# A change to a kernel

A Trainium2 kernel in raw Bass. Each change is traced through the code before it is run; then its result is given, and at the end why.

## The inputs

The reference program's inputs, by name, type and shape:

~~~text
x: float32 [8, 256, 256]
ctx_1024: float32 [8, 256, 256]
g_xattn: float32 [2]
g_ffn: float32 [2]
L0_xattn_ln_l_w: float32 [256]
L0_xattn_ln_l_b: float32 [256]
L0_xattn_ln_c_w: float32 [256]
L0_xattn_ln_c_b: float32 [256]
L0_xattn_Wq: float32 [256, 1024]
L0_xattn_Wkv: float32 [256, 2048]
L0_xattn_Wo: float32 [1024, 256]
L0_xattn_bo: float32 [256]
L0_ffn_wg: float32 [32, 256]
L0_ffn_w1: float32 [32, 256, 256]
L0_ffn_w2: float32 [32, 256, 256]
L0_ffn_w3: float32 [32, 256, 256]
L0_ffn_sw1: float32 [256, 256]
L0_ffn_sw2: float32 [256, 256]
L0_ffn_sw3: float32 [256, 256]
L1_xattn_Wq: float32 [256, 256]
L1_xattn_bq: float32 [256]
L1_xattn_Wk: float32 [256, 256]
L1_xattn_bk: float32 [256]
L1_xattn_Wv: float32 [256, 256]
L1_xattn_bv: float32 [256]
L1_xattn_Wo: float32 [256, 256]
L1_xattn_bo: float32 [256]
L1_xattn_rel: float32 [16, 65]
L1_ffn_weight: float32 [256, 256]
~~~

## The kernel

This version passes the check below. Parts that the changes do not touch are left out, as marked.

~~~python
from contextlib import ExitStack
import numpy as np
import concourse.bass as bass
from concourse import mybir
P = 128
ALU = mybir.AluOpType
ACT = mybir.ActivationFunctionType
F32 = mybir.dt.float32
F32R = mybir.dt.float32r
U32 = mybir.dt.uint32
AX = mybir.AxisListType
EPS = 1e-5
# ... lines 13 to 16 left out
def flamingo_kernel(
    nc: bass.Bass,
    x, ctx_in, g_xattn, g_ffn,
# ... lines 20 to 23 left out
):
    B, S, D = x.shape
# ... lines 26 to 28 left out
    E, F = wg.shape[0], w1.shape[2]
    K, G, LG = 4, 8, 4
    N = B * S
    NT = N // P
    T = S // P
    C = D // P
    CAP = int(1.25 * N * K / E)
    H1 = rel.shape[0]
    DK = D // H1
# ... lines 38 to 42 left out
    scratch_xe = nc.dram_tensor("scratch_xe", [E * CAP, D], F32, kind="Internal").ap()
    scratch_oe = nc.dram_tensor("scratch_oe", [E * CAP, D], F32, kind="Internal").ap()
    with stack as keep:
        def alloc(where):
            def sb(name, shape, dt=F32):
                return where.enter_context(nc.sbuf_tensor(name, shape, dt))
            return sb
        sb = alloc(keep)
# ... lines 51 to 56 left out
        row_index = sb("row_index", [P, NT, K], U32)
        row_weight = sb("row_weight", [P, NT, K])
        area = sb("area", [P, AREA])[:]
        carve = carver(area)
        xfT_all = carve([P, C, N])
        s1, s3, s2 = carve([P, C, D]), carve([P, C, D]), carve([P, C, D])
        shared_loaded = keep.enter_context(nc.semaphore("shared_loaded"))
        router = Router(nc, keep, locals())
        xattn0(nc, keep, locals())
        l1_parts = {n: [sb(f"l1_{n}_{part}", [P, C, D], F32R) for part in ("hi", "lo")] for n in ("wq", "wk", "wv", "wo")}
        swT = sb("swT", [P, C, D], F32R)
        sel = {n: [sb(f"sel{n}_{part}", [P, 4, 2, 4, DK], F32R) for part in ("hi", "lo")] for n in ("q", "k")}
        b_cols = sb("b_cols", [P, 2, C])
        b_neg = sb("b_neg", [P, C])
# ... lines 71 to 76 stand in the diff
    def sb(n, shape, dt=F32):
        return phase.enter_context(nc.sbuf_tensor(f"{name}_{n}", shape, dt))
    def ps(n, shape, dt=F32):
        return phase.enter_context(nc.psum_tensor(f"{name}_{n}", shape, dt))
    def sem(n):
        return keep.enter_context(nc.semaphore(f"{name}_{n}"))
    return sb, ps, sem
def carver(area):
    used = [0]
    def carve(shape, dt=F32):
        size = int(np.prod(shape[1:]))
        part = area[:, used[0]:used[0] + size]
        used[0] += size + size % 2
        assert used[0] <= AREA, used
        if dt != F32:
            part = part.bitcast(dt)
        if len(shape) == 2:
            return part
        dims = "abc"[:len(shape) - 1]
        return part.rearrange(f"p ({' '.join(dims)}) -> p {' '.join(dims)}", **dict(zip(dims, shape[1:])))
    return carve
class Ordered:
    def __init__(self, engine, sem, per_round):
        self.engine, self.sem, self.per_round = engine, sem, per_round
        self.base, self.count = 0, 0
    def start(self, rnd, done=0):
        self.base, self.count = rnd * self.per_round, done
# ... lines 104 to 108 left out
class Router:
    def __init__(self, nc, keep, env):
        E, K, G, LG, T, C, D, S = (env[k] for k in ("E", "K", "G", "LG", "T", "C", "D", "S"))
        self.nc, self.env = nc, env
        own_sb, _, sem = make_tools(nc, keep, keep, "r")
        carve = env["carve"]
        def sb(name, shape, dt=F32):
            return carve(shape, dt)
# ... lines 117 to 119 left out
        self.before = sb("before", [P, P])
# ... lines 121 to 159 left out
        self.turned = sem("turned")
# ... lines 161 to 174 left out
        self.E, self.K, self.G, self.LG, self.T, self.C, self.S = E, K, G, LG, T, C, S
# ... lines 176 to 181 left out
    def rows(self, b, t):
# ... lines 183 to 188 left out
    def wait_sent(self, eng, b, p):
        eng.wait_ge(self.scattered[p], 8 * self.T * self.K * (b - p) + 16 * self.T * self.K)
    def moments_of(self, b):
        nc, T = self.nc, self.T
# ... lines 193 to 196 left out
        self.dve.sem_inc(self.seen, 1)
        for t in range(T):
            nc.vector.bn_aggr(self.moments[:, t, :], self.stats[:, t, :]).then_inc(self.moments_ready, 1)
    def normalise(self, b, p):
        nc, T = self.nc, self.T
        self.dve.wait_ge(self.rstd_ready, b + 1)
        for t in range(T):
            nc.vector.tensor_scalar(self.xf[p][:, t, :], self.rows(b, t),
                                    self.moments[:, t, 0:1], self.rstd[:, t:t + 1], ALU.subtract, ALU.mult).then_inc(self.xf_ready, 1)
    def shift(self, b, logits, freed=None):
        nc, T, E = self.nc, self.T, self.E
# ... lines 208 to 211 left out
        nc.vector.tensor_tensor(self.logits[:], raw, self.neg_max[:].unsqueeze(2).to_broadcast([P, T, E]), ALU.add).then_inc(self.shifted_ready, 1)
        if freed is not None:
            self.dve.wait_ge(self.shifted_ready, b + 1)
            self.dve.sem_inc(freed, 1)
    def groups(self, b):
        nc, T, E, G, LG = self.nc, self.T, self.E, self.G, self.LG
# ... lines 218 to 222 left out
        self.dve.sem_inc(self.seen, 1)
# ... lines 224 to 226 left out
        self.dve.sem_inc(self.seen, 1)
# ... lines 228 to 234 left out
    def experts(self, b):
        nc, T, E, K, G = self.nc, self.T, self.E, self.K, self.G
# ... lines 237 to 242 left out
        self.dve.sem_inc(self.seen, 1)
# ... lines 244 to 246 left out
        self.dve.sem_inc(self.seen, 1)
# ... lines 248 to 256 left out
        self.dve.sem_inc(self.chosen_ready, 1)
    def index(self, b, p, places, freed=None):
        nc, T, E, K, CAP = self.nc, self.T, self.E, self.K, self.CAP
        row_index, row_weight = self.env["row_index"], self.env["row_weight"]
        spread = [P, T, K, E]
        self.own.done(nc.vector.tensor_reduce(self.wsum[:], self.etop[:, :, 0:K], AX.X, ALU.add))
        self.dve.wait_ge(self.places_ready, b + 1)
        self.step(nc.vector.tensor_tensor(self.epos[:], self.ehot[:], places.rearrange("p (t e) -> p t e", e=E).unsqueeze(2).to_broadcast(spread), ALU.mult))
        self.dve.sem_inc(self.places_used, 1)
        if freed is not None:
            self.dve.sem_inc(freed, 1)
        self.own.done(nc.vector.tensor_scalar(self.wsum[:], self.wsum[:], 1e-9, None, ALU.add))
        self.own.done(nc.vector.tensor_copy(self.earlier[:, 0, :], self.earlier[:, T, :]))
        self.step(nc.vector.tensor_reduce(self.pos[:], self.epos[:], AX.X, ALU.add))
        self.own.done(nc.vector.reciprocal(self.rwsum[:], self.wsum[:]))
        self.own.done(nc.vector.tensor_scalar(self.fits[:], self.pos[:], float(CAP), None, ALU.is_lt))
        self.step(nc.vector.scalar_tensor_tensor(out=self.dest[:], in0=self.eidx_f[:], scalar=float(CAP), in1=self.pos[:], op0=ALU.mult, op1=ALU.add))
        self.own.done(nc.vector.tensor_tensor(self.kept[:], self.dest[:], self.fits[:], ALU.mult))
        self.own.done(nc.vector.tensor_tensor(self.weight[:], self.etop[:, :, 0:K], self.rwsum[:].unsqueeze(2).to_broadcast([P, T, K]), ALU.mult))
        self.step(nc.vector.tensor_scalar(self.away[:], self.fits[:], -FAR, FAR, ALU.mult, ALU.add))
        nc.vector.tensor_tensor(self.send_index[p][:], self.kept[:], self.away[:], ALU.add).then_inc(self.index_ready, 1)
        self.own.done(nc.vector.tensor_tensor(row_weight[:, bass.ds(T * b, T), :], self.weight[:], self.fits[:], ALU.mult))
        self.own.done(nc.vector.tensor_copy(row_index[:, bass.ds(T * b, T), :], self.kept[:]))
        assert self.own.count == ROUTE_STEPS
# ... lines 281 to 289 left out
    def rstds(self, pool, b, p):
        nc, T, eps, neg_half = self.nc, self.T, self.env["eps"], self.env["neg_half"]
        pool.wait_ge(self.moments_ready, T * (b + 1))
        nc.gpsimd.tensor_tensor(self.var_eps[:], self.moments[:, :, 1], eps[:, 0:T], ALU.add).then_inc(self.own_pool, 1)
# ... lines 294 to 332 left out
        T = self.T
        self.nc.tensor.matmul(places, self.before[:], self.chosen[:].rearrange("p t e -> p (t e)"), start=True, stop=False)
        self.nc.tensor.matmul(places, self.ones[:], self.earlier[:, 0:T, :].rearrange("p t e -> p (t e)"), start=False, stop=True).then_inc(self.places_ready, 1)
def xattn0(nc, keep, env):
    x, ctx_in, g_xattn, g_ffn = env["x"], env["ctx_in"], env["g_xattn"], env["g_ffn"]
# ... lines 338 to 342 left out
    B, D, INNER, T, C, PAIRS, D0, H0 = (env[k] for k in ("B", "D", "INNER", "T", "C", "PAIRS", "D0", "H0"))
    H1, WIDTH, E, CAP, router, wg = (env[k] for k in ("H1", "WIDTH", "E", "CAP", "router", "wg"))
    sw1, sw2, sw3, s1, s2, s3, shared_loaded = (env[k] for k in ("sw1", "sw2", "sw3", "s1", "s2", "s3", "shared_loaded"))
    S = T * P
# ... lines 347 to 351 left out
    with ExitStack() as phase:
        sb, ps, sem = make_tools(nc, phase, keep, "a")
# ... lines 354 to 361 left out
        cin = [sb(f"cin{i}", [P, T, D]) for i in range(2)]
# ... lines 363 to 368 left out
        turned = sb("turned", [P, C, S])
# ... lines 370 to 383 left out
        ZR = 2
# ... lines 385 to 408 left out
        xb_ready = sem("xb_ready")
# ... lines 410 to 415 left out
        xn_ready = sem("xn_ready")
        ready = {n: sem(f"{n}_in_bank") for n in ("ctx", "lat", "projection", "late")}
# ... lines 418 to 421 left out
        scores_ready = sem("scores_ready")
# ... lines 423 to 431 left out
        USES = (("ctx", 1, 0), ("lat", 1, 0), ("k0", 1, 0), ("fold", -1, 1), ("q0", 1, 1), ("r0", -1, 2), ("r1", -1, 2), ("k1", 1, 2),
# ... lines 433 to 436 left out
        FIRST = ("ctx", "lat", "q0", "k0", "q1", "k1", "q2", "k2", "q3", "k3", "v0", "v1", "v2", "v3")
# ... lines 438 to 441 left out
        for i, use in enumerate([(n, 0) for n in FIRST] + [u for b in range(B) for j in range(PAIRS) for u in uses_at(b, j)] + [(n, LAST) for n in LATE]):
            where[use] = (i % 2, i // 2)
        nth = {}
# ... lines 445 to 454 left out
        def _(sp):
            def load(b):
                p = b % 2
                sp.dma_start(x_all[:, T * b:T * (b + 1), :], x_rows[b]).then_inc(inputs_loaded[p], 16)
                sp.dma_start(cin[p][:], c_rows[b]).then_inc(inputs_loaded[p], 16)
# ... lines 460 to 475 left out
            for b in range(B):
# ... lines 477 to 480 left out
                if b == 0:
                    sp.wait_ge(rel_stored, 16)
                    sp.wait_ge(consts_ready, 3)
                    for j in range(ZERO_DMAS):
                        rows = scratch_xe[j * P * ZR:(j + 1) * P * ZR, :]
# ... lines 486 to 532 left out
        def _(dve):
# ... lines 534 to 571 left out
            def take(name, b):
                k, _ = where[name, b]
                bank = ps_work[:, k, :]
                if name in ("ctx", "lat"):
                    dve.wait_ge(front_hi, 2 * b + ("ctx", "lat").index(name) + 1)
                    hi, lo = turned2[name]
                    nc.vector.tensor_tensor(lo[:], turned[:], hi[:].bitcast(F32), ALU.subtract).then_inc(front_lo, 1)
                elif name == "fold":
                    dve.wait_ge(ready["late"], nth[name, b])
                    nc.vector.reciprocal(rinv, bank[0:H0, 0:S]).then_inc(bank_free[k], 1)
                    wait_emptied(dve, name, b)
                    nc.vector.tensor_copy(rinv2[0], rinv).then_inc(rinv_ready, 1)
                    dve.wait_ge(rinv_ready, 2 * b + 1)
                    nc.vector.tensor_tensor(rinv2[1], rinv, rinv2[0].bitcast(F32), ALU.subtract).then_inc(rinv_ready, 1)
                elif name[0] == "r":
                    n = int(name[1])
                    dve.wait_ge(ready["late"], nth[name, b])
                    o = (oT_late[:] if n == 3 else oT_own[b % 2][:, 2 * n:2 * n + 2, :]).rearrange("p m s -> p (m s)")
                    nc.vector.tensor_tensor(o, o, bank, ALU.mult).then_inc(bank_free[k], 1)
                elif name[0] == "y":
                    t = int(name[1])
                    dve.wait_ge(ready["late"], nth[name, b])
                    dve.wait_ge(xb_ready, b + 1)
                    nc.vector.scalar_tensor_tensor(x_all[:, T * b + t, :], bank[:, 0:D], tgates[:, 0:1], x_all[:, T * b + t, :],
                                                   ALU.mult, ALU.add).then_inc(bank_free[k], 1)
                    if t == T - 1:
                        wait_emptied(dve, "y0", b)
                        wait_emptied(dve, "y1", b)
                        dve.sem_inc(x_updated, 1)
                elif name == "places":
                    router.index(b, b % 2, bank[:, 0:T * E], bank_free[k])
                elif name == "logits":
                    router.shift(b, bank[:, 0:T * E], bank_free[k])
# ... lines 605 to 670 left out
        def _(act):
            def take(name, b):
                k, _ = where[name, b]
                bank = ps_work[:, k, :]
                if name in ("ctx", "lat"):
                    n = ("ctx", "lat").index(name)
                    act.wait_ge(ready[name], b + 1)
                    act.wait_ge(front_lo, 2 * b + n)
                    for c in range(C):
                        nc.scalar.activation(turned[:, c, :], bank[:, c * S:(c + 1) * S], ACT.Identity,
                                             bias=affine[:, 3 - 2 * n, c:c + 1], scale=affine[:, 2 - 2 * n, c:c + 1]).then_inc(turned_out, 1)
                    act.wait_ge(turned_out, C * (2 * b + n + 1))
                    act.sem_inc(bank_free[k], 1)
                    nc.scalar.copy(turned2[name][0][:], turned[:]).then_inc(front_hi, 1)
                elif name[0] in "qk":
                    act.wait_ge(ready["projection"], nth[name, b])
                    m = 2 * int(name[1])
                    nc.scalar.copy(qkT[name[0]][b % 2][:, m:m + 2, :].rearrange("p m s -> p (m s)"), bank).then_inc(bank_free[k], 1)
                elif name[0] == "v":
                    act.wait_ge(ready["projection"], nth[name, b])
                    t, half = divmod(int(name[1]), 2)
                    hs = H0 // 2
                    nc.scalar.copy(v_heads[b % 2][:, t, half * hs:(half + 1) * hs, :], bank.rearrange("p (h d) -> p h d", d=D0)).then_inc(bank_free[k], 1)
                elif name == "xf":
                    router.take_turned(act, b, bank)
                    act.wait_ge(router.xfT_ready, b + 1)
                    act.sem_inc(bank_free[k], 1)
            def exp(g):
                act.wait_ge(scores_ready, g + 1)
# ... lines 700 to 737 left out
        def _(pe):
# ... lines 739 to 742 left out
            def use(name, b):
# ... lines 744 to 746 left out
                if name in ("ctx", "lat"):
                    rows = {"ctx": cn, "lat": xn}[name]
                    pe.wait_ge({"ctx": cn_ready, "lat": xn_ready}[name], T * (b + 1))
# ... lines 750 to 752 left out
                    ins.then_inc(ready[name], 1)
                elif name[0] in "qk" and name[1:]:
                    src, w = {"q": ("lat", w2[0]), "k": ("ctx", w2[1])}[name[0]]
                    pe.wait_ge(front_lo, 2 * b + ("ctx", "lat").index(src) + 1)
# ... lines 757 to 763 left out
                    ins.then_inc(ready["projection"], 1)
                elif name[0] == "v":
# ... lines 766 to 772 left out
                    ins.then_inc(ready["projection"], 1)
                elif name == "fold":
                    pe.wait_ge(o_out, OUTS * (b + 1))
                    nc.tensor.matmul(bank[0:H0, 0:S], fold[:].rearrange("p j h -> p (j h)"), sums, start=True, stop=True).then_inc(ready["late"], 1)
                elif name[0] == "r":
# ... lines 778 to 783 left out
                    ins.then_inc(ready["late"], 1)
                elif name[0] == "y":
# ... lines 786 to 794 left out
                    ins.then_inc(ready["late"], 1)
# ... lines 796 to 801 left out
            def scores(b, j):
# ... lines 803 to 808 left out
                for h in range(2):
                    rows = slice(h * D0, (h + 1) * D0)
# ... lines 811 to 813 left out
                ins.then_inc(scores_ready, 1)
# ... lines 815 to 849 left out
            for name in FIRST:
                use(name, 0)
# ... lines 852 to 857 left out
            for name in LATE:
                use(name, LAST)
def moe(nc, keep, env):
# ... lines 861 to 864 left out
    E, CAP, NT, D, F, C = (env[k] for k in ("E", "CAP", "NT", "D", "F", "C"))
# ... lines 866 to 875 left out
    with ExitStack() as phase:
        sb, ps, sem = make_tools(nc, phase, keep, "m")
# ... lines 878 to 880 left out
        T = NT // env["B"]
# ... lines 882 to 909 left out
        sign_ready = sem("sign_ready")
        sign_turned = sem("sign_turned")
        swT_ready = sem("swT_ready")
# ... lines 913 to 919 stand in the diff
        sh_gated = sem("sh_gated")
        z_ready = sem("z_ready")
        z_out = sem("z_out")
# ... lines 923 to 947 left out
        block = phase.enter_context(nc.Block())
        @block.sync
        def _(sp):
# ... lines 951 to 955 left out
            def load_xe(e, p):
                for lo, hi, rows in tails:
                    src = scratch_xe[bass.ds(e * CAP + lo * P, (hi - lo) * rows)].rearrange("(c p) d -> p c d", p=rows)
                    sp.dma_start(xe[p][0:rows, lo:hi, :], src).then_inc(xe_loaded[p], 16)
# ... lines 960 to 965 stand in the diff
                sp.dma_start(d, r.partition_broadcast(P)).then_inc(l1_loaded, 16)
            for n, r in enumerate((bq1, bk1)):
                sp.dma_start(b_cols[:, n, :], r.rearrange("(c p) -> p c", p=P), allow_slow_non_contiguous=True).then_inc(l1_loaded, 16)
# ... lines 969 to 990 left out
        def _(pool):
# ... lines 992 to 998 left out
            def split_w2(e, p):
                pool.wait_ge(w2_loaded[p], 8 * (e - p) + 16)
                pool.wait_ge(o_ready, 2 * max(e - 1, 0) if isinstance(e, int) else 2 * (e - 1))
                pool.sem_inc(router.seen, 1)
# ... lines 1003 to 1022 left out
        def _(dve):
# ... lines 1024 to 1033 left out
            def layer1_weights():
                dve.wait_ge(l1_loaded, 16 * 9)
                nc.vector.tensor_scalar(l1_rows["wq"][:], l1_rows["wq"][:], -SCALE1, None, ALU.mult).then_inc(own_dve, 1)
                nc.vector.tensor_scalar(b_neg[:], b_cols[:, 0, :], -SCALE1, None, ALU.mult).then_inc(lo_ready, 1)
                nc.vector.tensor_scalar(bo1_g[:], bo1_row, tgates[:, 1:2], None, ALU.mult).then_inc(lo_ready, 1)
# ... lines 1039 to 1050 left out
            def add_shared(g):
                for half in range(2):
# ... lines 1053 to 1055 left out
                    nc.vector.scalar_tensor_tensor(out=at, in0=ps_out[:, half, :], scalar=tgates[:, 2:3], in1=at,
                                                   op0=ALU.mult, op1=ALU.add).then_inc(z_out, 1)
            def shared_a(g):
# ... lines 1059 to 1061 left out
                for m in range(FC):
                    nc.vector.scalar_tensor_tensor(out=act_a[:, m, :], in0=act_t[:, m, :], scalar=1.0, in1=ps_h[:, 0, m, :],
                                                   op0=ALU.add, op1=ALU.mult).then_inc(sh_a, 1)
            def shared_gated(g):
                dve.wait_ge(sh_a, FC * (g + 1))
                dve.wait_ge(sh_ready, 2 * g + 2)
                for m in range(FC):
                    nc.vector.scalar_tensor_tensor(out=gated[:, m, :], in0=act_a[:, m, :], scalar=0.5, in1=ps_h[:, 1, m, :],
                                                   op0=ALU.mult, op1=ALU.mult).then_inc(sh_gated, 1)
# ... lines 1071 to 1091 left out
            def gate(e):
                dve.wait_ge(tanh_ready, e + 1)
                dve.wait_ge(gated_lo, e)
                for m in range(FC):
                    nc.vector.scalar_tensor_tensor(out=e_a[:, m, :], in0=e_tanh[:, m, :], scalar=1.0, in1=ps_h[:, 0, m, 0:CAP],
                                                   op0=ALU.add, op1=ALU.mult).then_inc(a_ready, 1)
                dve.wait_ge(a_ready, FC * (e + 1))
                dve.wait_ge(h_ready, 2 * e + 2)
                for m in range(FC):
                    nc.vector.scalar_tensor_tensor(out=e_gated[:, m, :], in0=e_a[:, m, :], scalar=0.5, in1=ps_h[:, 1, m, 0:CAP],
                                                   op0=ALU.mult, op1=ALU.mult).then_inc(gated_ready, 1)
# ... lines 1103 to 1118 left out
        def _(act):
# ... lines 1120 to 1146 left out
            def put_outputs(e, p):
                for n, (lo, hi, rows) in enumerate(tails):
                    act.wait_ge(o_ready, 2 * e + n + 1)
                    if n == 0:
                        act.wait_ge(stored[p], 16 * (e - p))
                    nc.scalar.copy(oe[p][0:rows, lo:hi, :], ps_out[0:rows, n, 0:(hi - lo) * D].rearrange("p (c d) -> p c d", d=D)).then_inc(oe_ready, 1)
                for n, (lo, hi, rows) in enumerate(tails):
                    act.wait_ge(oe_ready, 2 * e + n + 1)
                    dst = scratch_oe[bass.ds(e * CAP + lo * P, (hi - lo) * rows)].rearrange("(c p) d -> p c d", p=rows)
                    act.dma_start(dst, oe[p][0:rows, lo:hi, :]).then_inc(stored[p], 16)
            def expert(e, p, inputs=True, weights=True):
# ... lines 1158 to 1161 left out
                if not (isinstance(e, int) and e == 0):
                    put_outputs(e - 1, 1 - p)
                if weights:
                    high_weights(e + 2, p)
# ... lines 1166 to 1173 stand in the diff
                pe.wait_ge((sh_a, sh_gated)[w], FC * g)
                for m in range(FC):
                    for c in range(C):
                        ins = nc.tensor.matmul(ps_h[:, w, m, :], (s1, s3)[w][:, c, m * P:(m + 1) * P], xfT[:, c, g * GS:(g + 1) * GS],
# ... lines 1178 to 1213 left out
            def turn(e, p):
                pe.wait_ge(xe_loaded[p], 16 * (e - p) + 32)
                pe.wait_ge(xeT_lo, e)
                for c in range(C):
                    for chunk in range(3):
                        rows = min(P, CAP - chunk * P)
                        ins = nc.tensor.transpose(ps_turn[:, c, chunk * P:chunk * P + rows],
                                                  xe[p][0:rows, chunk, c * P:(c + 1) * P], ident[0:rows, 0:rows])
# ... lines 1222 to 1237 left out
            def output(e, p):
                pe.wait_ge(w2_lo, e + 1)
                pe.wait_ge(gated_lo, e + 1)
                for n, (lo, hi, rows) in enumerate(tails):
                    pe.wait_ge(oe_ready, 2 * e)
                    for chunk in range(lo, hi):
                        for m in range(FC):
                            ins = product(ps_out[0:rows, n, (chunk - lo) * D:(chunk - lo + 1) * D],
                                          [a[:, m, chunk * P:chunk * P + rows] for a in gated2[p]], [a[:, m, :] for a in w2_2[p]],
# ... lines 1247 to 1266 left out
def xattn1(nc, keep, env):
    ctx_in, out = env["ctx_in"], env["out"]
    w2, swT, sel, b_cols, b_neg, bv_row, bo_g = (env[k] for k in ("l1_parts", "swT", "sel", "b_cols", "b_neg", "bv_row", "bo1_g"))
    x_all, ident, neg_half, eps, tgates, rel_bias = (env[k] for k in ("x_all", "ident", "neg_half", "eps", "tgates", "rel_bias"))
    row_index, row_weight, scratch_oe = env["row_index"], env["row_weight"], env["scratch_oe"]
    B, T, C, D, K, DK = (env[k] for k in ("B", "T", "C", "D", "K", "DK"))
    H = env["H1"]
    S = T * P
# ... lines 1275 to 1279 left out
    WORK = 3
    with ExitStack() as phase:
        sb, ps, sem = make_tools(nc, phase, keep, "c")
        carve = carver(env["area"])
        ps_scores = ps("scores", [P, 2, T, S])
# ... lines 1285 to 1291 stand in the diff
        x2 = [carve([P, T, D]) for i in range(2)]
        xb = [carve([P, T, D]) for i in range(2)]
        stats = sb("stats", [P, 2, T, 6])
# ... lines 1295 to 1297 left out
        xn = carve([P, T, D])
        x3 = [carve([P, T, D]) for i in range(2)]
        x3n = sb("x3n", [P, T, D])
        o_rows = x3n
        turned2 = {n: [sb(f"{n}T_{part}", [P, C, S], F32R) for part in ("hi", "lo")] for n in ("ctx", "x", "x3", "o")}
# ... lines 1303 to 1305 left out
        s_neg = carve([P, 2, T, S])
        max_neg = sb("max_neg", [P, 2, T])
        probs = carve([P, 2, T, S])
        rinv = sb("rinv", [P, T, H])
        pT = sb("pT", [P, SLOTS, T, S])
        o_parts = sb("o_parts", [P, H // GR, S])
        USES = (("ctx", True, 0), ("oj0", False, 2), ("oj1", False, 2), ("k", True, 2), ("o", False, 4), ("x", True, 4), ("y", False, 6),
                ("k0", True, 6), ("q", True, 7), ("k1", True, 8), ("q0", True, 9), ("q1", True, 10), ("v", True, 11),
# ... lines 1314 to 1323 stand in the diff
        stack_in_bank = sem("stack_in_bank")
# ... lines 1325 to 1331 stand in the diff
        out_rows = out.rearrange("b (t p) d -> b p t d", p=P)
        def slots(eng, slot):
            slot(0, 0, True, False)
            with eng.Fori(0, B // 2 - 1) as i:
                slot(2 * i + 1, 1, True, True)
                slot(2 * i + 2, 0, True, True)
            slot(B - 1, 1, False, True)
# ... lines 1339 to 1356 stand in the diff
            n = H * b + h + 1
            return max(n, 0) if isinstance(n, int) else n
        def groups(b, h):
            n = H // GR * b + h // GR + 1
            return max(n, 0) if isinstance(n, int) else n
        def copies(b, h):
# ... lines 1363 to 1366 left out
            return (max(n_act, 0), max(n_dve, 0)) if isinstance(b, int) else (n_act, n_dve)
# ... lines 1368 to 1373 left out
        block = phase.enter_context(nc.Block())
        @block.sync
        def _(sp):
            def load(b):
                sp.dma_start(cin[:], c_rows[bass.ds(b, 1)].rearrange("b p t d -> p (b t) d")).then_inc(ctx_loaded, 16)
# ... lines 1379 to 1388 stand in the diff
            with sp.Fori(2, B // 2) as i:
                for p in range(2):
                    b = 2 * i + p
                    sp.wait_ge(ready["ctx"], b)
                    load(b)
# ... lines 1394 to 1397 left out
            for p in range(2):
                sp.wait_ge(stored[p], 16 * B // 2)
        @block.gpsimd
        def _(pool):
            oc = Ordered(pool, own_combine, 2)
            def gather(b):
                pool.wait_ge(gathered, 16 * T * K * b)
                pool.wait_ge(summed, b)
                nc.gpsimd.tensor_copy(index_now[:], row_index[:, bass.ds(T * b, T), :]).then_inc(index_copied, 1)
                pool.wait_ge(index_copied, b + 1)
                pool.sem_inc(env["router"].seen, 1)
                for t in range(T):
                    for k in range(K):
                        nc.gpsimd.indirect_dma_start(
# ... lines 1412 to 1420 stand in the diff
                oc.done(nc.gpsimd.tensor_tensor(rows[:, :, 0:2, :], rows[:, :, 0:2, :], rows[:, :, 2:4, :], ALU.add))
                oc.wait()
                pool.wait_ge(xn_ready, max(T * (b - 1), 0) if isinstance(b, int) else T * (b - 1))
                pool.wait_ge(xb_ready, max(b - 1, 0) if isinstance(b, int) else b - 1)
                nc.gpsimd.tensor_tensor(x2[p][:], rows[:, :, 0, :], rows[:, :, 1, :], ALU.add).then_inc(summed, 1)
            def rstds(b, late):
                mine = (own_front_rstd, own_late_rstd)[late]
                pool.wait_ge((f_moments, l_moments)[late], T * (b + 1))
                nc.gpsimd.tensor_tensor(var_eps[:, late, :], moments[:, late, :, 1], eps[:, 0:T], ALU.add).then_inc(mine, 1)
                pool.wait_ge(mine, b + 1)
                nc.gpsimd.tensor_tensor(rstd[:, late, :], var_eps[:, late, :], neg_half[:, 0:T], ALU.pow).then_inc((f_rstd, l_rstd)[late], 1)
            def with_bias(b, p):
                pool.wait_ge(x2_ready, T * (b + 1))
                nc.gpsimd.tensor_tensor(xb[p][:], x2[p][:], bo_g[:].unsqueeze(1).to_broadcast([P, T, D]), ALU.add).then_inc(xb_ready, 1)
            def slot(b, p, more, behind, combines, gathers):
                if more:
                    rstds(b + 1, 0)
                if combines:
                    combine(b + 2, p)
                if gathers:
                    gather(b + 3)
                if behind:
                    rstds(b - 1, 1)
# ... lines 1444 to 1451 stand in the diff
            combine(1, 1)
            gather(2)
            slot(0, 0, True, False, True, True)
# ... lines 1455 to 1462 left out
        def _(dve):
            of = Ordered(dve, own_front, T)
            ol = Ordered(dve, own_late, T)
            def front(b, p, step=None):
                if step in (None, 0):
                    dve.wait_ge(summed, b + 1)
                    of.start(b)
                    for t in range(T):
                        nc.vector.scalar_tensor_tensor(out=x2[p][:, t, :], in0=x2[p][:, t, :], scalar=tgates[:, 2:3],
                                                       in1=x_all[:, bass.ds(T * b + t, 1), :].rearrange("p t d -> p (t d)"),
                                                       op0=ALU.mult, op1=ALU.add).then_inc(x2_ready, 1)
                if step in (None, 1):
                    dve.wait_ge(x2_ready, T * (b + 1))
                    for t in range(T):
                        of.done(nc.vector.bn_stats(stats[:, 0, t, :], x2[p][:, t, :]))
                if step in (None, 2):
                    of.wait()
                    dve.sem_inc(env["router"].seen, 1)
                    for t in range(T):
                        nc.vector.bn_aggr(moments[:, 0, t, :], stats[:, 0, t, :]).then_inc(f_moments, 1)
                if step in (None, 3):
                    dve.wait_ge(f_rstd, b + 1)
                    dve.wait_ge(ready["x"], b)
                    for t in range(T):
                        nc.vector.tensor_scalar(xn[:, t, :], x2[p][:, t, :], moments[:, 0, t, 0:1], rstd[:, 0, t:t + 1],
                                                ALU.subtract, ALU.mult).then_inc(xn_ready, 1)
            def late(b, p, step=None):
# ... lines 1490 to 1494 left out
                if step in (None, 1):
                    ol.wait()
                    dve.sem_inc(env["router"].seen, 1)
                    for t in range(T):
                        nc.vector.bn_aggr(moments[:, 1, t, :], stats[:, 1, t, :]).then_inc(l_moments, 1)
                if step in (None, 2):
                    dve.wait_ge(l_rstd, b + 1)
                    dve.wait_ge(ready["x3"], b)
                    for t in range(T):
                        nc.vector.tensor_scalar(x3n[:, t, :], x3[p][:, t, :], moments[:, 1, t, 0:1], rstd[:, 1, t:t + 1],
                                                ALU.subtract, ALU.mult).then_inc(x3n_ready, 1)
            def take(name, b, p):
                if name not in STACKS:
                    bank = ps_work[:, BANK[name], :]
                    free = bank_free[BANK[name]]
                    if name in ("ctx", "x3", "x", "o"):
# ... lines 1511 to 1514 left out
                    elif name in ("q", "k"):
# ... lines 1516 to 1518 left out
                        for c in range(C):
                            ins = nc.vector.scalar_tensor_tensor(out=lo[:, c, :], in0=bank[:, c * S:(c + 1) * S], scalar=bias_col[:, c:c + 1],
                                                                 in1=hi[:, c, :].bitcast(F32), op0=ALU.add, op1=ALU.subtract)
                        ins.then_inc(free, 1)
                    elif name == "v":
                        dve.wait_ge(ready["v"], b + 1)
                        dve.wait_ge(pv_ready, groups(b - 2, H - 1))
                        nc.vector.tensor_tensor(v_cols[p][:, :, :, 0:DK], bank.rearrange("p (t h d) -> p t h d", t=T, d=DK),
                                                bv_row[:].rearrange("p (h d) -> p h d", d=DK).unsqueeze(1).to_broadcast([P, T, H, DK]),
                                                ALU.add).then_inc(v_ready, 1)
                        dve.wait_ge(v_ready, b + 1)
                        dve.sem_inc(free, 1)
                    elif name in ("oj0", "oj1"):
                        t = int(name[2])
                        joined = bank[:, 0:H * (DK + 1)].rearrange("p (h d) -> p h d", d=DK + 1)
                        dve.wait_ge(ready[name], b + 1)
                        nc.vector.reciprocal(rinv[:, t, :], joined[:, :, DK]).then_inc(rinv_ready, 1)
                        dve.wait_ge(rinv_ready, T * b + t + 1)
                        dve.wait_ge(ready["o"], b)
                        nc.vector.tensor_tensor(o_rows[:, t, :].rearrange("p (h d) -> p h d", d=DK), joined[:, :, 0:DK],
                                                rinv[:, t, :].unsqueeze(2).to_broadcast([P, H, DK]), ALU.mult).then_inc(free, 1)
                    elif name == "y":
                        dve.wait_ge(ready["y"], b + 1)
                        dve.wait_ge(xb_ready, b + 1)
                        dve.wait_ge(stored[p], 8 * (b - p))
                        for t in range(T):
                            ins = nc.vector.scalar_tensor_tensor(out=x3[p][:, t, :], in0=bank[:, t * D:(t + 1) * D], scalar=tgates[:, 1:2],
                                                                 in1=xb[p][:, t, :], op0=ALU.mult, op1=ALU.add)
                            ins.then_inc(x3_ready, 1)
                        dve.wait_ge(x3_ready, T * (b + 1))
                        dve.sem_inc(free, 1)
                    else:
                        dve.wait_ge(ready["ff"], b + 1)
                        for t in range(T):
                            nc.vector.scalar_tensor_tensor(out=x3[p][:, t, :], in0=bank[:, t * D:(t + 1) * D], scalar=tgates[:, 3:4],
                                                           in1=x3[p][:, t, :], op0=ALU.mult, op1=ALU.add).then_inc(fin_ready, 1)
                        dve.wait_ge(fin_ready, T * (b + 1))
                        dve.sem_inc(free, 1)
            def bias(b, h):
                dve.wait_ge(probs_ready, T * heads(b, h - 2))
                dve.wait_ge(scores_ready, heads(b, h))
                dve.sem_inc(env["router"].seen, 1)
                for t in range(T):
                    nc.vector.tensor_tensor_reduce(s_neg[:, h % 2, t, :], ps_scores[:, h % 2, t, :], rel_bias[:, h, (1 - t) * P:(1 - t) * P + S],
                                                   1.0, 3.0e38, ALU.add, ALU.min, max_neg[:, h % 2, t:t + 1]).then_inc(biased, 1)
            def copy_probs(b, h):
                if h % H in BY_DVE:
                    dve.wait_ge(turned, heads(b, h))
                    dve.wait_ge(pv_ready, groups(b, h - SLOTS))
                    nc.vector.tensor_copy(pT[:, h % SLOTS], ps_turn[:, h % 2]).then_inc(pT_dve, 1)
            def slot(b, p, more, behind):
                for h in range(H):
# ... lines 1571 to 1578 left out
                    empty_banks(take, b, p, h, more, behind)
                    for n in range(len(FRONT_AT)):
                        if more and h == FRONT_AT[n]:
                            front(b + 1, 1 - p, n)
                    if behind and h in LATE_AT:
# ... lines 1584 to 1593 stand in the diff
            copy_probs(B - 1, H - 1)
            take("oj0", B - 1, 1)
            take("oj1", B - 1, 1)
            take("o", B - 1, 1)
            take("y", B - 1, 1)
            late(B - 1, 1)
            take("x3", B - 1, 1)
            take("ff", B - 1, 1)
        @block.scalar
        def _(act):
            def take(name, b, p):
                bank = ps_work[:, BANK[name], :]
                if name in ("ctx", "x3", "x", "o"):
                    act.wait_ge(ready[name], b + 1)
                    nc.scalar.copy(turned2[name][0][:].rearrange("p c s -> p (c s)"), bank).then_inc(hi_out[name], 1)
                elif name in ("q", "k"):
                    act.wait_ge(ready[name], b + 1)
                    bias_col = (b_neg, b_cols[:, 1, :])[name == "k"]
                    for c in range(C):
# ... lines 1613 to 1620 stand in the diff
                for h in range(H):
                    if h == 2 and behind:
                        parts_out(b - 1, 1)
                    if h == H // 2 + 2:
                        parts_out(b, 0)
                    act.wait_ge(biased, T * heads(b, h))
                    act.wait_ge(turned, heads(b, h - 2))
                    for t in range(T):
                        nc.scalar.activation(probs[:, h % 2, t, :], s_neg[:, h % 2, t, :], ACT.Exp, bias=max_neg[:, h % 2, t:t + 1],
                                             scale=-1.0).then_inc(probs_ready, 1)
                    empty_banks(take, b, p, h, more, behind)
# ... lines 1632 to 1635 left out
            def copy_probs(b, h):
                if h % H not in BY_DVE:
                    act.wait_ge(turned, heads(b, h))
                    act.wait_ge(pv_ready, groups(b, h - SLOTS))
                    nc.scalar.copy(pT[:, h % SLOTS], ps_turn[:, h % 2]).then_inc(pT_act, 1)
            def parts_out(b, half):
# ... lines 1642 to 1649 stand in the diff
            take("o", B - 1, 1)
            take("x3", B - 1, 1)
        @block.tensor
        def _(pe):
            ahead_uses = [sum(1 for n, a, _ in USES if a and BANK[n] == k) for k in range(WORK)]
            behind_uses = [sum(1 for n, a, _ in USES if not a and BANK[n] == k) for k in range(WORK)]
# ... lines 1656 to 1663 stand in the diff
                k = BANK[name]
                pe.wait_ge(bank_free[k], before[k] + used[k])
                place[name] = used[k]
                used[k] += 1
                return ps_work[:, k, :]
            def emptied(name):
                pe.wait_ge(bank_free[BANK[name]], before[BANK[name]] + place[name] + 1)
# ... lines 1671 to 1685 left out
            def use(name, b, p):
                bank = fill(name)
                if name == "ctx":
                    pe.wait_ge(ctx_loaded, 16 * (b + 1))
                    ins = turn(bank, cin)
                elif name == "x":
                    pe.wait_ge(xn_ready, T * (b + 1))
# ... lines 1693 to 1700 left out
                elif name in ("q", "k"):
                    src = {"q": "x", "k": "ctx"}[name]
# ... lines 1703 to 1714 left out
                elif name == "v":
                    ins = project(bank, turned2["ctx"], w2["wv"])
# ... lines 1717 to 1733 left out
                ins.then_inc(stack_in_bank if name in STACKS else ready[name], 1)
            def scores(b, p, h):
                m, at = h // 2, slice(64 * (h % 2), 64 * (h % 2) + 64)
                pe.wait_ge(biased, T * heads(b, h - 2))
# ... lines 1738 to 1740 left out
                ins.then_inc(scores_ready, 1)
            def turn_probs(b, h):
                pe.wait_ge(probs_ready, T * heads(b, h))
# ... lines 1744 to 1747 left out
                ins.then_inc(turned, 1)
            def values(b, p, h):
# ... lines 1750 to 1757 left out
                if g == 0:
                    pe.wait_ge(v_ready, b + 1)
                    pe.wait_ge(v_ones, 2)
# ... lines 1761 to 1765 left out
            def stacks_ready():
                for k in range(WORK):
                    pe.wait_ge(bank_free[k], before[k] + used[k])
            def slot(b, p, more, behind):
                start_slot(b)
                for h in range(H):
                    if h == 2:
                        for k in range(WORK):
                            pe.wait_ge(bank_free[k], before[k])
# ... lines 1775 to 1780 left out
                        scores(b + 1, 1 - p, h + 2 - H)
                    if h >= 2:
                        values(b, p, h - 2)
                    elif behind:
# ... lines 1785 to 1793 stand in the diff
            slots(pe, slot)
            values(B - 1, 1, H - 2)
            values(B - 1, 1, H - 1)
            start_slot(B)
            for k in range(WORK):
                before[k] -= ahead_uses[k]
            for name, ahead, _ in USES:
                if not ahead:
                    use(name, B - 1, 1)
# ... lines 1803 to 1820 left out
~~~

## The check

Each version is built for the chip and then run in the instruction-level simulator with its race detector on. The run must end, and the outputs must be finite and agree with the reference within bounds. A version can fail by a data race, a semaphore race, a deadlock, NaN or inf, wrong values, a read of memory that it has not written, or a refusal by the build. The simulator fills memory that was never written with NaN and refuses most reads of bytes that still belong to an earlier tile.

## Change 1, to the kernel above

~~~diff
--- before.py
+++ after.py
@@ -71,6 +71,9 @@
         bv_row = sb("bv_row", [P, D])
         bo1_g = sb("bo1_g", [P, D])
         rel_bias = sb("rel_bias", [P, H1, 3 * P])
+        cin1 = sb("cin1", [P, T, D])
+        ctx_loaded = keep.enter_context(nc.semaphore("ctx_loaded"))
+        experts_stored = [keep.enter_context(nc.semaphore(f"experts_stored{i}")) for i in range(2)]
         moe(nc, keep, locals())
         xattn1(nc, keep, locals())
 def make_tools(nc, phase, keep, name):
@@ -913,7 +916,7 @@
         w13_loaded = [sem(f"w13_loaded{i}") for i in range(2)]
         w2_loaded = [sem(f"w2_loaded{i}") for i in range(2)]
         xe_loaded = [sem(f"xe_loaded{i}") for i in range(2)]
-        stored = [sem(f"stored{i}") for i in range(2)]
+        stored = env["experts_stored"]
         sh_ready = sem("sh_ready")
         sh_tanh = sem("sh_tanh")
         sh_a = sem("sh_a")
@@ -960,6 +963,7 @@
             load_w13(0, 0)
             load_w13(1, 1)
             load_w2(0, 0)
+            sp.dma_start(env["cin1"][:], env["ctx_in"][0].rearrange("(t p) d -> p t d", p=P)).then_inc(env["ctx_loaded"], 16)
             for w, n in ((Wq1, "wq"), (Wk1, "wk"), (Wv1, "wv"), (Wo1, "wo"), (sign_w, "sw")):
                 sp.dma_start(l1_rows[n][:], w.rearrange("(c p) n -> p c n", p=P)).then_inc(l1_loaded, 16)
             for r, d in ((bv1, bv_row[:]), (bo1, bo1_row)):
@@ -1166,8 +1170,6 @@
             take_inputs(0, 0)
             experts(act, expert)
             put_outputs(E - 1, 1)
-            for p in range(2):
-                act.wait_ge(stored[p], 16 * E)
         @block.tensor
         def _(pe):
             def shared_h(g, w):
@@ -1285,7 +1287,7 @@
         ps_turn = ps("turn", [P, 2, T, S])
         ps_o = ps("o", [P, 2, S])
         ps_work = ps("work", [P, WORK, 512])
-        cin = carve([P, T, D])
+        cin = env["cin1"]
         index_now = sb("index_now", [P, T, K], U32)
         rows = carve([P, T, K, D])
         weight_now = sb("weight_now", [P, T, K])
@@ -1314,10 +1316,10 @@
                 ("x3", False, 11), ("k2", True, 12), ("ff", False, 13), ("k3", True, 14), ("q2", True, 15), ("q3", True, 15))
         BANK = {u[0]: n % WORK for n, u in enumerate(USES)}
         names = ("v_ones", "own_front", "own_late", "own_combine", "f_moments", "f_rstd", "l_moments", "l_rstd", "index_copied",
-                 "weight_copied", "summed", "x2_ready", "xb_ready", "xn_ready", "scores_ready", "biased", "probs_ready", "turned",
+                 "weight_copied", "combined", "summed", "x2_ready", "xb_ready", "xn_ready", "scores_ready", "biased", "probs_ready", "turned",
                  "pT_act", "pT_dve", "pv_ready", "o_parts_out", "rinv_ready", "v_ready", "own_front_rstd",
                  "own_late_rstd", "x3_ready", "x3n_ready", "fin_ready")
-        (v_ones, own_front, own_late, own_combine, f_moments, f_rstd, l_moments, l_rstd, index_copied, weight_copied, summed,
+        (v_ones, own_front, own_late, own_combine, f_moments, f_rstd, l_moments, l_rstd, index_copied, weight_copied, combined, summed,
          x2_ready, xb_ready, xn_ready, scores_ready, biased, probs_ready, turned, pT_act, pT_dve, pv_ready, o_parts_out, rinv_ready,
          v_ready, own_front_rstd, own_late_rstd, x3_ready, x3n_ready, fin_ready) = [sem(n) for n in names]
         ready = {u[0]: sem(f"{u[0]}_in_bank") for u in USES if len(u[0]) != 2 or u[0][0] not in "qk"}
@@ -1325,7 +1327,7 @@
         STACKS = [u[0] for u in USES if u[0] not in ready]
         hi_out = {n: sem(f"{n}_hi_out") for n in ("ctx", "k", "o", "x3", "x", "q")}
         bank_free = [sem(f"bank_free{i}") for i in range(WORK)]
-        ctx_loaded = sem("ctx_loaded")
+        ctx_loaded = env["ctx_loaded"]
         gathered = sem("gathered")
         stored = [sem(f"stored{i}") for i in range(2)]
         c_rows = ctx_in.rearrange("b (t p) d -> b p t d", p=P)
@@ -1339,18 +1341,22 @@
         def uses_at(h, more, behind):
             return [(n, ahead) for n, ahead, at in USES if at == h and (more if ahead else behind)]
         FIRST = [n for n, ahead, _ in USES if ahead and n[0] not in "xq"] + [n for n, ahead, _ in USES if ahead and n[0] in "xq"]
-        FIRST_STACKS = [n for n in FIRST if n in STACKS]
+        SECOND = [n for n in FIRST if n[0] not in "xq" and n != "k3"]
+        IN_FIRST = [(n, 0) for n in FIRST if n in SECOND or n == "k3"] + [(n, 1) for n in SECOND] + [(n, 0) for n in FIRST if n[0] in "xq"]
+        FIRST_STACKS = [(n, b) for n, b in IN_FIRST + [(n, 1) for n in STACKS if n not in SECOND] if n in STACKS]
         def empty_banks(take, b, p, h, more, behind):
             for lag in (2, 1):
                 if h >= lag:
                     for name, ahead in uses_at(h - lag, more, behind):
-                        if lag == (1 if name == "y" else 2):
+                        if lag == (1 if name == "y" else 2) and in_slot(name, ahead, b):
                             take(name, b + 1 if ahead else b - 1, 1 - p)
             if h >= 2:
                 return
             if behind:
                 for name, _ in uses_at(H + h - 2, True, False):
                     take(name, b, p)
+        def in_slot(name, ahead, b):
+            return not (ahead and isinstance(b, int) and b == 0 and name in SECOND)
         FRONT_AT = (0, 1, 1, 3)
         LATE_AT = (7, 8, 9)
         def heads(b, h):
@@ -1379,10 +1385,7 @@
             def store(b, p):
                 sp.wait_ge(fin_ready, T * (b + 1))
                 sp.dma_start(out_rows[bass.ds(b, 1)].rearrange("b p t d -> p (b t) d"), x3[p][:]).then_inc(stored[p], 16)
-            load(0)
-            sp.wait_ge(ready["ctx"], 1)
-            load(1)
-            for b in (2, 3):
+            for b in (1, 2, 3):
                 sp.wait_ge(ready["ctx"], b)
                 load(b)
             store(0, 0)
@@ -1412,9 +1415,9 @@
                             out=rows[:, t, k, :], out_offset=None, in_=scratch_oe,
                             in_offset=bass.IndirectOffsetOnAxis(ap=index_now[:, t, k:k + 1], axis=0)).then_inc(gathered, 16)
             def combine(b, p):
-                oc.start(b)
+                oc.start(b - 1)
                 nc.gpsimd.tensor_copy(weight_now[:], row_weight[:, bass.ds(T * b, T), :]).then_inc(weight_copied, 1)
-                pool.wait_ge(weight_copied, b + 1)
+                pool.wait_ge(weight_copied, b)
                 pool.wait_ge(gathered, 16 * T * K * (b + 1))
                 oc.done(nc.gpsimd.tensor_tensor(rows[:], rows[:], weight_now[:].unsqueeze(3).to_broadcast([P, T, K, D]), ALU.mult))
                 oc.wait()
@@ -1444,8 +1447,9 @@
                     pool.wait_ge(x3_ready, T * b)
                 if more:
                     with_bias(b + 1, 1 - p)
+            for p in range(2):
+                pool.wait_ge(env["experts_stored"][p], 16 * env["E"])
             gather(0)
-            combine(0, 0)
             rstds(0, 0)
             gather(1)
             with_bias(0, 0)
@@ -1584,10 +1588,26 @@
                         late(b - 1, 1 - p, LATE_AT.index(h))
             for i in range(2):
                 nc.vector.memset(v_cols[i][:, :, :, DK:STRIP], 1.0).then_inc(v_ones, 1)
-            for name in FIRST:
-                if name == "x":
+            def combine_first():
+                dve.wait_ge(gathered, 16 * T * K)
+                for k in range(K):
+                    for t in range(T):
+                        w = row_weight[:, t, k:k + 1]
+                        if k:
+                            dve.wait_ge(combined, T * (k - 1) + t + 1)
+                            ins = nc.vector.scalar_tensor_tensor(out=x2[0][:, t, :], in0=rows[:, t, k, :], scalar=w, in1=x2[0][:, t, :],
+                                                                 op0=ALU.mult, op1=ALU.add)
+                        else:
+                            ins = nc.vector.tensor_scalar(x2[0][:, t, :], rows[:, t, k, :], w, None, ALU.mult)
+                        ins.then_inc(combined, 1)
+                dve.wait_ge(combined, T * K)
+                dve.sem_inc(summed, 1)
+            for name, b in IN_FIRST:
+                if (name, b) == ("k", 1):
+                    combine_first()
+                if (name, b) == ("v", 1):
                     front(0, 0)
-                take(name, 0, 0)
+                take(name, b, b)
             bias(0, 0)
             slots(dve, slot)
             copy_probs(B - 1, H - 2)
@@ -1613,8 +1633,11 @@
                         nc.scalar.activation(qk2[name][0][:, c, :], bank[:, c * S:(c + 1) * S], ACT.Identity, bias=bias_col[:, c:c + 1],
                                              scale=1.0).then_inc(hi_out[name], 1)
                 elif name in STACKS:
-                    order = FIRST_STACKS if isinstance(b, int) and b == 0 else STACKS
-                    act.wait_ge(stack_in_bank, len(STACKS) * b + order.index(name) + 1)
+                    if isinstance(b, int) and b < 2:
+                        nth = FIRST_STACKS.index((name, b))
+                    else:
+                        nth = len(STACKS) * b + STACKS.index(name)
+                    act.wait_ge(stack_in_bank, nth + 1)
                     m = 2 * int(name[1])
                     nc.scalar.copy(stacked[name[0]][p][:, m:m + 2, :].rearrange("p m s -> p (m s)"), bank).then_inc(bank_free[BANK[name]], 1)
             def slot(b, p, more, behind):
@@ -1642,8 +1665,8 @@
                 act.wait_ge(pv_ready, groups(b, H // 2 * (half + 1) - 1))
                 act.wait_ge(ready["oj1"], b)
                 nc.scalar.copy(o_parts[:, 2 * half:2 * half + 2, :], ps_o[:]).then_inc(o_parts_out, 1)
-            for name in FIRST:
-                take(name, 0, 0)
+            for name, b in IN_FIRST:
+                take(name, b, b)
             slots(act, slot)
             copy_probs(B - 1, H - 1)
             parts_out(B - 1, 1)
@@ -1656,8 +1679,11 @@
             before, used = [0] * WORK, [0] * WORK
             place = {}
             def start_slot(b):
+                if isinstance(b, int) and b == 0:
+                    for n in place:
+                        place[n] -= used[BANK[n]]
                 for k in range(WORK):
-                    before[k] = ahead_uses[k] if isinstance(b, int) and b == 0 else \
+                    before[k] = used[k] if isinstance(b, int) and b == 0 else \
                         (ahead_uses[k] + behind_uses[k]) * b + ahead_uses[k] - behind_uses[k]
                     used[k] = 0
             def fill(name):
@@ -1785,9 +1811,11 @@
                         values(b - 1, 1 - p, H + h - 2)
                     turn_probs(b, h)
                     for name, ahead in uses_at(h, more, behind):
+                        if not in_slot(name, ahead, b):
+                            continue
                         use(name, b + 1 if ahead else b - 1, 1 - p)
-            for name in FIRST:
-                use(name, 0, 0)
+            for name, b in IN_FIRST:
+                use(name, b, b)
             stacks_ready()
             scores(0, 0, 0)
             scores(0, 0, 1)
~~~

### Trace

1. The diff in order.
- `cin1` [P,T,D], `ctx_loaded` and `experts_stored[2]` are now made in `keep`.
- `moe`: `stored` becomes `experts_stored`. SP gains an early `cin1` load. ACT loses its two final `wait_ge(stored[p], 16 * E)`.
- `xattn1`: `cin` leaves the carve. Semaphore `combined` is added. `IN_FIRST`, `SECOND`, `FIRST_STACKS` and `in_slot` reorder the prologue. SP's `load(0)` goes.
- Pool `combine` is rebased by one. Pool waits for `experts_stored`, and `combine(0, 0)` goes.
- DVE gains `combine_first`. ACT has new stack numbers. PE has new bank bookkeeping.

2. Sizes. `(1 - t) * P` with width 3P gives T=2 and S=256. A 512-word bank holding C*S gives C=2 and D=256. The slot positions and head pairs give H=16. `cin1` adds 2 KiB per partition while the xattn1 carve shrinks by the same amount. The total cannot be formed.

3. Order lists. `FIRST` is ctx,k,k0,k1,v,k2,k3,x,q,q0,q1,q2,q3. `IN_FIRST` is ctx..k3 for batch 0, then ctx,k,k0,k1,v,k2 for batch 1, then x,q,q0..q3 for batch 0. Banks by n%3:
- bank 0: ctx,k,y,k1,v,ff,q3
- bank 1: oj0,o,k0,q0,x3,k3
- bank 2: oj1,x,q,q1,k2,q2

4. Do the PE counts agree?
- After the prologue `used` is [9,4,6]. `stacks_ready` waits for exactly these.
- `start_slot(0)` subtracts 9, 4 and 6 from the places and makes them `before`. Batch 1's k has absolute place 5, so relative -4, and `emptied("k")` for k3 in slot 0 waits 9-4+1=6, which is right.
- Slot 0 then adds q3 to bank 0, q0 and k3 to bank 1, and x,q,q1,q2 to bank 2. The totals are [10,6,10].
- Slot 1's formula gives 2*ahead = [10,6,10]. The counts agree. Later slots keep the old formula.

5. Could ACT wait for the wrong stack? `FIRST_STACKS` is k0..k3 (0), k0..k2 (1), q0..q3 (0), then q0,q1,k3,q2,q3 (1), 16 entries. (k3,1) is 13. It is taken in slot 1 at h=0 with `b` a loop value, so the other branch gives 8*1+5=13. q2 and q3 give 14 and 15 on both sides. (q0,1) is 11 and is taken in slot 0 with b+1=1. PE fills in this same order.

6. Single buffers. Does (k,1) overwrite the split k while k0..k3 of batch 0 need it? ACT waits `ready["k"]` >= 2, and PE issues k(1) after k3(0). The skill's TensorE page states that matmuls complete in program order. ctx(1) comes after v(0) and k(0) in the same way. k3(1) needs k of batch 1, next replaced in slot 1. DVE's v(1) waits `groups(-1, 15)` = -4+3+1 = 0, and `v_cols[1]` is the other buffer.

7. The context load. The early DMA gives 16, and PE's ctx(0) waits 16. SP then waits `ready["ctx"]` >= 1 before load(1), and >= 2 and >= 3 before the next two. One load is in flight at a time, and `cin1` has no other user in print. `ctx_in[0]` rearranged "(t p) d" has the shape of `cin1`.

8. `combine_first`. DVE waits `gathered` >= 16*8=128, the full count of gather(0). Can gather(1) help fill that count? It waits `summed` >= 1, which DVE raises afterwards, so no.
- t=0 and t=1 at k=0 write `x2[0]` and raise `combined` to 2. k=1,t=0 waits for 1, k=1,t=1 waits for 2, and k=3,t=1 waits 2*2+1+1=6. The final wait is 8, then `sem_inc(summed, 1)`.
- Scalars are fp32 [P,1] slices of `row_weight` and the operands are in SBUF, so the forms are legal.
- `rows` is reused by gather(1) only after `summed`.

9. Pool. combine(1) starts round 0 and waits `weight_copied` >= 1, the first such copy, and `gathered` >= 256. It raises `summed` to 2. combine(2) has round 1 and `weight_copied` >= 2. rstds(0,0) waits for `f_moments` from front(0,0), which precedes DVE's (v,1). DVE step 3 waits for `f_rstd`. There is no cycle: gather(0) needs only `experts_stored`.

10. Does gather read `scratch_oe` in time? Each expert issues two stores (`tails`), so each parity reaches 32*E/2=16*E, and Pool waits for both before gather(0). The DRAM side is closed.

11. The removed ACT waits also guarded the source. `act.dma_start(dst, oe[p][0:rows, lo:hi, :])` reads `oe` in SBUF. The last `put_outputs(E - 1, 1)` issues two stores, and inside `moe` nothing now waits for them. The last in-phase wait on parity 0 is at e=E-2 and covers only earlier experts, so four stores can be open.

12. Who can write those bytes next? If `oe` comes from the `m` phase or from the area, it is released and xattn1's tensors lie over it. Only Pool waits for `experts_stored`. DVE starts at once with `nc.vector.memset(v_cols[i]...)`. PE turns `cin1`, which is already loaded, and ACT writes `turned2["ctx"][0]`; (k,0), (k0,0) and (v,0) follow. None of these passes through Pool. `combine_first` is the first DVE step after Pool's wait, and it stands only before (k,1).

13. Could the block's end order it? The stores are asynchronous, and the skill's DMA page says that only the full semaphore count shows a DMA finished. An engine barrier at block exit does not stand for that count in print. `oe`'s allocation is left out, so its overlap with an early-written tensor is not shown. Memory touched only by `rows`, `x2` or `x3` would be safe, as would memory past xattn1's extent.

14. Weighing. Counts, stack order, double buffers and the first combine all close. The open place is the unfinished `oe` store against xattn1's early writes. xattn1 has many tensors written before any dependence on Pool: `v_cols`, `turned2["ctx"]`, the split and stacked k. An overlap is therefore plausible but not certain. The forecast is a data race on SBUF between a last expert store reading `oe` and an early DVE or ACT write of the next phase, with a sizeable chance that the layout avoids it.

Verdict before the run: it fails with a data race (chance of passing: 50 in 100).

### Result

The version passed the check.

## Why change 1 passed

A near version failed with a data race:

~~~text
RaceCondition: Single-core race (core 0)
READ(c_oT_hi) without proper synchronization with prior op WRITE(c_oT_hi) which is Activation instruction #689, but this READ is only synchronized with Activation instructions through #688.
Prior Instruction I-8008 : ACT TensorCopy wait:S[c_o_in_bank]>=R[Activation_tmp_7895] out=[dt.float32r@c_oT_hi_set:[[512, 128], [1, 512]]] in=[dt.float32@c_work_set+512:[[1536, 128], [1, 512]]]  update:S[c_o_hi_out]++1
[cut]
~~~

From that version to this one:

~~~diff
--- before.py
+++ after.py
@@ -1342,6 +1342,6 @@
             return [(n, ahead) for n, ahead, at in USES if at == h and (more if ahead else behind)]
         FIRST = [n for n, ahead, _ in USES if ahead and n[0] not in "xq"] + [n for n, ahead, _ in USES if ahead and n[0] in "xq"]
-        SECOND = [n for n in FIRST if n[0] not in "xq"]
-        IN_FIRST = [(n, b) for b in range(2) for n in SECOND] + [(n, 0) for n in FIRST if n not in SECOND]
+        SECOND = [n for n in FIRST if n[0] not in "xq" and n != "k3"]
+        IN_FIRST = [(n, 0) for n in FIRST if n in SECOND or n == "k3"] + [(n, 1) for n in SECOND] + [(n, 0) for n in FIRST if n[0] in "xq"]
         FIRST_STACKS = [(n, b) for n, b in IN_FIRST + [(n, 1) for n in STACKS if n not in SECOND] if n in STACKS]
         def empty_banks(take, b, p, h, more, behind):
~~~

The easiest place to break is the carry of late uses into the next slot. `USES` puts `k3` at 14, and with H = 16 the branch `for name, _ in uses_at(H + h - 2, True, False): take(name, b, p)` takes it at h = 0 of the next slot. That branch never calls `in_slot`, so slot 1 takes `("k3", 1)` whatever the prologue did.

The near version kept `k3` in `SECOND`. The prologue filled and took it, `in_slot` stopped PE from filling it in slot 0, and ACT took it again in slot 1. That take ends in `.then_inc(bank_free[BANK[name]], 1)`: one increment of `bank_free[1]` for which PE made no fill. `o` uses bank 1 too. PE's bank waits then run one ahead, so likely its read of `c_oT_hi` for `y` needs only ACT #688, not the copy #689. The reader is not named in the message.

`n != "k3"` removes the double take: PE fills `("k3", 1)` in slot 0 and ACT takes it once. `k2`, at 12, is taken at h = 14 of its own slot, where `in_slot` does guard it. The rule, one take per fill, comes from the code; the message shows the early read.

The trace in hindsight. Step 14 went wrong by turning steps 11 to 13 into a forecast. Step 12 says "If `oe` comes from the `m` phase or from the area", and step 13 grants that the overlap "is not shown". A race between a DMA's read of SBUF and an engine's write needs a shared byte and a missing order, and no printed line puts an early xattn1 tensor over `oe`. What is printed is the DRAM order, `pool.wait_ge(env["experts_stored"][p], 16 * env["E"])` before `gather(0)`. The run reports no race; it does not say whether layout or ordering protected `oe`, and it settles nothing about the chip.

Step 5 stood at the real risk: it found `("k3", 1)` taken in slot 1 at h = 0, and index 13 is right. It checked only the stack number. It never asked why `k3` alone is left out of `SECOND`, nor that the carry branch lacks `in_slot`. Step 4's totals, [9,4,6] and [10,6,10], recount correctly, but they count PE's fills and not the takes that free the banks.

To carry over. When uses of a pipeline move from a slot into the prologue, count fills and takes of each bank separately, and check that takes carried into the next slot pass the same filter as the fills.
